# A change to a kernel

A Trainium2 kernel in raw Bass. Each change is traced through the code before it is run; then its result is given, and at the end why.

## The inputs

From the reference program:

~~~python
kernel_name = 'mk_gnn_ffn_d4_gnn_r32_3b1894'
~~~

The reference program's inputs, by name, type and shape:

~~~text
x: float32 [256, 768]
src: int32 [8192]
dst: int32 [8192]
edge_type_34: int32 [8192]
L0_gnn_W1: float32 [768, 6144]
L0_gnn_a_src1: float32 [8, 768]
L0_gnn_a_dst1: float32 [8, 768]
L0_gnn_b1: float32 [6144]
L0_gnn_W2: float32 [6144, 768]
L0_gnn_a_src2: float32 [1, 768]
L0_gnn_a_dst2: float32 [1, 768]
L0_gnn_b2: float32 [768]
L0_ffn_fc1_w: float32 [96, 768]
L0_ffn_fc1_b: float32 [96]
L0_ffn_fc2_w: float32 [768, 96]
L0_ffn_fc2_b: float32 [768]
L0_ffn_gate_pair: float32 [6, 2, 768]
L0_ffn_atom_in_w: float32 [5, 96, 768]
L0_ffn_atom_in_b: float32 [5, 96]
L0_ffn_atom_out_w: float32 [5, 768, 96]
L0_ffn_atom_out_b: float32 [5, 768]
L0_ffn_balance_bias: float32 [6, 2]
L1_gnn_W1: float32 [768, 6144]
L1_gnn_a_src1: float32 [8, 768]
L1_gnn_a_dst1: float32 [8, 768]
L1_gnn_b1: float32 [6144]
L1_gnn_W2: float32 [6144, 768]
L1_gnn_a_src2: float32 [1, 768]
L1_gnn_a_dst2: float32 [1, 768]
L1_gnn_b2: float32 [768]
L1_ffn_W1: float32 [512, 768]
L1_ffn_b1: float32 [512]
L1_ffn_W2: float32 [768, 512]
L1_ffn_b2: float32 [768]
L1_ffn_Wo: float32 [768, 768]
L1_ffn_bo: float32 [768]
L1_ffn_gamma: float32 [768]
L1_ffn_beta: float32 [768]
L2_gnn_W: float32 [768, 768]
L2_gnn_b: float32 [768]
L2_ffn_router_w: float32 [768, 8]
L2_ffn_router_b: float32 [8]
L2_ffn_w1: float32 [8, 768, 64]
L2_ffn_w2: float32 [8, 768, 64]
L2_ffn_w3: float32 [8, 64, 768]
L3_gnn_W_rel: float32 [34, 768, 768]
L3_gnn_W_root: float32 [768, 768]
L3_gnn_b_rgcn: float32 [768]
L3_gnn_W_gcn: float32 [768, 768]
L3_gnn_b_gcn: float32 [768]
L3_ffn_Wr: float32 [768, 8]
L3_ffn_br: float32 [8]
L3_ffn_W1: float32 [8, 768, 96]
L3_ffn_b1: float32 [8, 96]
L3_ffn_W2: float32 [8, 96, 768]
L3_ffn_b2: float32 [8, 768]
L3_ffn_ln_g: float32 [768]
L3_ffn_ln_b: float32 [768]
~~~

## The kernel

This version passes the check below. Parts that the changes do not touch are left out, as marked.

~~~python
from contextlib import ExitStack, contextmanager
import numpy as np
import concourse.bass as bass
from concourse import mybir
FP32 = mybir.dt.float32
BF16 = mybir.dt.bfloat16
FP32R = mybir.dt.float32r
INT32 = mybir.dt.int32
UINT32 = mybir.dt.uint32
ALU = mybir.AluOpType
ACT = mybir.ActivationFunctionType
AX = mybir.AxisListType
P = 128
N = 256
M = N // P
D = 768
K = D // P
E = 8192
ET = E // P
G = 4
RING = 3
HEADS = 8
REL = 34
HALF = D // 2
NONE = -1.0e30
LN_EPS = 1e-5
# ... lines 27 to 32 stand in the diff
EXP3, HID3 = 8, 96
class Steps:
    def __init__(self, eng, sem):
        self.eng, self.sem, self.base, self.n = eng, sem, 0, 0
    def __call__(self, ins):
        ins.then_inc(self.sem, 1)
        self.n += 1
        self.eng.wait_ge(self.sem, self.base + self.n)
    @contextmanager
    def loop(self, first, last, each):
        before = self.n
        with self.eng.Fori(first, last) as i:
            self.base, self.n = (i - first) * each + before, 0
            yield i
            assert self.n == each, self.n
        self.base, self.n = 0, before + (last - first) * each
def gnn_ffn_kernel(nc, t):
    ctx = ExitStack()
    with ctx:
        def sb(name, shape, dt=FP32):
            return ctx.enter_context(nc.sbuf_tensor(name, shape, dt))
        def sem(name):
            return ctx.enter_context(nc.semaphore(name))
        w_in = sb("w_in", [P, 2, 3, D])
# ... lines 57 to 59 left out
        xT_hi = sb("xT_hi", [P, K, N], FP32R)
        xT_lo = sb("xT_lo", [P, K, N], FP32R)
# ... lines 62 to 64 left out
        hid_lo = sb("hid_lo", [P, K, N], FP32R)
        z_b = sb("z_b", [P, K, N])
        h_sb = z_b[:, :, :].rearrange("p (m a) n -> p m (a n)", m=M)
# ... lines 68 to 76 stand in the diff
        hbias_bc = sb("hbias_bc", [P, D])
        b1c = sb("b1c", [P, 2, HEADS * K])
        sbias = sb("sbias", [P, 16])
        ident = sb("ident", [P, P])
        ones = sb("ones", [P, P])
        tril = sb("tril", [P, P])
        zero = sb("zero", [P, 512], BF16)
        zrow = sb("zrow", [P, N])
        iota = sb("iota", [P, N], BF16)
# ... lines 86 to 88 left out
        edge_f = sb("edge_f", [P, 3, ET])
        key = sb("key", [P, ET])
# ... lines 91 to 101 left out
        cnt = sb("cnt", [P, 2, M, N])
# ... lines 103 to 109 left out
        ct = scores_b
        prob = sb("prob", [P, M, N])
        alpha = sb("alpha", [P, M, N])
        aT_hi = sb("aT_hi", [P, M, N], FP32R)
        aT_lo = sb("aT_lo", [P, M, N], FP32R)
        small = sb("small", [P, 8])
# ... lines 116 to 127 left out
        rw_hi = sb("rw_hi", [P, K * 8], FP32R)
        rw_lo = sb("rw_lo", [P, K * 8], FP32R)
        rb = sb("rb", [P, 8])
# ... lines 131 to 140 stand in the diff
        cells = table.rearrange("r (n o) -> (r n) o", o=1)
        key_rows = nc.dram_tensor("key_rows", (ET // G, G * P), FP32, kind="Internal").ap()
        w_full = [sem("w_full_0"), sem("w_full_1")]
        w_row = [sem("w_row_0"), sem("w_row_1")]
        w_high = [sem("w_high_0"), sem("w_high_1")]
        w_low = [sem("w_low_0"), sem("w_low_1")]
        w_used = sem("w_used")
        ld_x, ld_edge, ld_const = sem("ld_x"), sem("ld_edge"), sem("ld_const")
        ld_a, ld_bias = sem("ld_a"), sem("ld_bias")
        ld_mid, ld_gate = sem("ld_mid"), sem("ld_gate")
        ld_ct = [sem("ld_ct0"), sem("ld_ct1")]
        zeroed, cleared = sem("zeroed"), sem("cleared")
        dve_step, pool_step, act_step = sem("dve_step"), sem("pool_step"), sem("act_step")
        consts = sem("consts")
        e_hot, e_used, e_cnt, e_mask = sem("e_hot"), sem("e_used"), sem("e_cnt"), sem("e_mask")
        b_same, b_first = sem("b_same"), sem("b_first")
        key_made, key_turned, key_kept, key_put, ld_key = [sem(s) for s in ("key_made", "key_turned", "key_kept", "key_put", "ld_key")]
        b_taken, b_turn, e_added = sem("b_taken"), sem("b_turn"), sem("e_added")
        e_cntT, e_deg, e_std, e_dinv = sem("e_cntT"), sem("e_deg"), sem("e_std"), sem("e_dinv")
        e_cntT_high, e_cntT_low = sem("e_cntT_high"), sem("e_cntT_low")
        seeded = sem("seeded")
        ln_var, ln_std, ln_xn, ln_t, ln_high, ln_low = [sem("ln_" + s) for s in ("var", "std", "xn", "t", "high", "low")]
        h_mm, h_kept, h_high, h_low = sem("h_mm"), sem("h_kept"), sem("h_high"), sem("h_low")
        scored, src_row, masked, exped, normed = [sem(s) for s in ("scored", "src_row", "masked", "exped", "normed")]
        aT_mm, aT_high, aT_low = sem("aT_mm"), sem("aT_high"), sem("aT_low")
        hid_high, hid_low = sem("hid_high"), sem("hid_low")
        att_mm, z_kept, z_neg, z_exp, elu = sem("att_mm"), sem("z_kept"), sem("z_neg"), sem("z_exp"), sem("elu")
        sum_mm, att2_mm, out_ready = sem("sum_mm"), sem("att2_mm"), sem("out_ready")
        f_mm = [sem(f"ffn{s}_mm") for s in range(4)]
        f_act = [sem(f"ffn{s}_act") for s in range(4)]
        f_dve = [sem(f"ffn{s}_dve") for s in range(4)]
# ... lines 172 to 181 stand in the diff
        SHAPES = {C_FFN0: (P, (3, 3), (ATOMS + 1) * FH), C_FFN0 + 1: (FH + 1, (3, 3), D), C_FFN1: (P, (3, 3), INNER),
                  C_FFN1 + 1: (P, (3, 1), D), C_FFN2: (P, (3, 3), INNER), C_FFN2 + 1: (P, (3, 3), INNER),
                  C_FFN2 + 2: (P, (3, 1), D), C_FFN3 + 1: (HID3 + 1, (3, 3), D), C_FFN3 + 2: (HID3 + 1, (1, 1), D)}
# ... lines 185 to 191 stand in the diff
        def flat(ap):
            return ap.rearrange("p a b -> p (a b)")
        NODE_BANKS = [[(3, 0, 512, 0), (5, 0, 256, 512)], [(6, 0, 512, 0), (7, 0, 256, 512)]]
        SUM_BANKS = [[(0, 0, 512, 0), (2, 0, 256, 512)], [(1, 0, 512, 0), (2, 256, 512, 512)]]
        TURNED = [(1, 2, 3), (2, 5, 4), (0, 1, 2), (2, 5, 4), (0, 1, 2), (0, 1, 2), (3, 4, 5), (4, 6, 7), (0, 1, 2)]
        SUMMED = [(0, SUM_BANKS[0][1]), (1, SUM_BANKS[1][1]), (0, SUM_BANKS[0][0]), (1, SUM_BANKS[1][0])]
# ... lines 198 to 204 stand in the diff
        def _(sp):
            sp.dma_start(x_sb[:, :, :], row_tiles(t["x"], P)).then_inc(ld_x, 16)
            for j, name in enumerate(("src", "dst", "edge_type_34")):
                sp.dma_start(edge_i[:, j, :], t[name]).then_inc(ld_edge, 16)
            def load(n, dram, shape=WHOLE):
                rows_, tiles, cols = shape
                even = rows_ - rows_ % 16
                for p in range(2):
                    part = row_tiles(dram, rows_)[:, p * tiles[0]:p * tiles[0] + tiles[p], :]
                    sp.wait_ge(w_high[p], n)
                    sp.wait_ge(w_low[p], n)
                    sp.dma_start(w_in[0:even, p, 0:tiles[p], 0:cols], part[0:even]).then_inc(w_full[p], 16)
                    if even < rows_:
                        sp.dma_start(w_in[even:rows_, p, 0:tiles[p], 0:cols], part[even:rows_]).then_inc(w_row[p], 16)
            def load_chunk(c, dram):
                load(nth(c), dram, SHAPES.get(c, WHOLE))
            def load_key(b):
                sp.wait_ge(b_same, b)
                sp.dma_start(flat(key_row[:, :, :]), key_rows[bass.ds(b, 1), :].rearrange("a n -> (a n)").partition_broadcast(P)).then_inc(ld_key, 16)
# ... lines 224 to 259 left out
        def _(pool):
            step = Steps(pool, pool_step)
            pool.memset(zrow[:, :], 0.0).then_inc(zeroed, 1)
            pool.memset(ones[:, :], 1.0).then_inc(consts, 1)
            pool.memset(zero[:, :], 0.0).then_inc(consts, 1)
            pool.memset(hat[:, :], 1.0).then_inc(w_used, 2)
            pool.memset(first[:, :], 0.0).then_inc(b_taken, 1)
            for p in range(2):
                pool.memset(small[:, p:p + 1], 0.0).then_inc(w_high[p], 1)
                pool.memset(small[:, 2 + p:3 + p], 0.0).then_inc(w_low[p], 1)
            step(pool.memset(ident[:, :], 0.0))
            step(pool.memset(tril[:, :], DUPLICATE + 1.0))
            pool.affine_select(out=ident[:, :], in_=ident[:, :], compare_op=ALU.not_equal, fill=1.0, base=0,
                               pattern=[[-1, P]], channel_multiplier=1).then_inc(consts, 1)
            pool.affine_select(out=tril[:, :], in_=tril[:, :], compare_op=ALU.is_gt, fill=1.0, base=0,
                               pattern=[[-1, P]], channel_multiplier=1).then_inc(consts, 1)
            pool.iota(iota[:, :], pattern=[[1, N]], base=0, channel_multiplier=0,
# ... lines 277 to 282 stand in the diff
                pool.wait_ge(e_added, b * (16 * G) + 16)
                pool.wait_ge(b_first, b + 1)
                pool.tensor_tensor(value[:, :], first[:, :], ones[:, 0:G], ALU.mult)
                step(pool.tensor_tensor(row_f[:, :], spill[:, bass.ds(b * G, G)], again[:, :], ALU.mult))
# ... lines 287 to 290 left out
            def add(b, g):
                pool.wait_ge(e_added, b * (16 * G) + (16 * g + 16))
                pool.sem_inc(b_turn, 1)
                pool.indirect_dma_start(
                    out=cells, out_offset=bass.IndirectOffsetOnAxis(ap=row_i[:, g:g + 1], axis=0),
                    in_=value[:, g:g + 1], in_offset=None, compute_op=ALU.add).then_inc(e_added, 16)
# ... lines 297 to 300 left out
            pool.wait_ge(consts, NCONST)
            step(pool.tensor_copy(dump_i[:, :], pcol[:, :]))
            pool.wait_ge(cleared, 16)
            pool.indirect_dma_start(
                out=cells, out_offset=bass.IndirectOffsetOnAxis(ap=dump_i[:, :], axis=0),
# ... lines 306 to 311 stand in the diff
                return pe.matmul(out, lhsT, rhs, start=start, stop=stop, **kw)
            def mm3(outs, lhsT, start, stop, **kw):
                for a in range(2):
                    for out, rhs in outs:
                        for b in range(2 - a):
                            last = mm(out, lhsT[a], rhs[b], start and a + b == 0, stop and a == 1, **kw)
                return last
            def part(hi, lo, *idx):
                return hi[idx], lo[idx]
            def weights(n):
                for p in range(2):
                    pe.wait_ge(w_low[p], n + 1)
            def chunk(c):
                weights(nth(c))
            def seed(banks):
                for b in banks:
                    last = mm(bank[b][:, :], zero[:, 0:P], zero[:, :], True, False, skip_group_check=True)
                return last
            def transposed(i):
                for m in range(M):
                    pe.wait_ge(ln_xn, 2 * i + m + 1)
                    for j in range(3):
                        for k in (2 * j, 2 * j + 1):
                            last = pe.transpose(bank[TURNED[i][j]][:, (k % 2) * N + m * P:(k % 2) * N + (m + 1) * P],
                                                xn[:, m, k * P:(k + 1) * P], ident[:, :])
                        if m == M - 1:
                            last.then_inc(ln_t, 1)
            def pair(mark, before, k):
                if k % 2 == 0:
                    pe.wait_ge(mark, before + k // 2 + 1)
            def nodes(m, banks, lhs, rhs, mark=None, before=0):
                n = len(lhs)
                for k in range(n):
                    if mark is not None:
                        pair(mark, before, k)
                    last = mm3([(bank[b][:, c0:c1], rhs(k, o, o + c1 - c0)) for (b, c0, c1, o) in banks[m]],
                               lhs[k], k == 0, k == n - 1)
                return last
            def add(m, lhs, rhs, end=False, mark=None, before=0):
                n = len(lhs)
                for k in range(n):
                    if mark is not None:
                        pair(mark, before, k)
                    last = mm3([(bank[b][:, c0:c1], rhs(k, o, o + c1 - c0)) for (b, c0, c1, o) in SUM_BANKS[m]],
                               lhs[k], False, end and k == n - 1, skip_group_check=True)
                return last
            def node_tile(hi, lo, m, ks):
                return [(hi[:, k, m * P:(m + 1) * P], lo[:, k, m * P:(m + 1) * P]) for k in range(ks)]
            def of_w(half, rows_=P):
                return lambda k, c0, c1: (w_hi[0:rows_, half, k, c0:c1], w_lo[0:rows_, half, k, c0:c1])
            def of_h(sm, c0, c1):
                return h_hi[:, sm, c0:c1], h_lo[:, sm, c0:c1]
# ... lines 364 to 377 left out
            def gat(layer, between=lambda: None):
                c0, n0, b0 = C_GAT[layer], NTH_GAT[layer], layer * HEADS
# ... lines 380 to 394 left out
                def down(h, n, i0, i1):
                    for i in range(i0, i1):
# ... lines 397 to 401 left out
                        last = mm3([(bank[b][:, c0_:c1], of_w(1)(k, o, o + c1 - c0_)) for (b, c0_, c1, o) in SUM_BANKS[m]],
                                   part(hid_hi, hid_lo, slice(0, P), k, slice(m * P, (m + 1) * P)), False,
                                   False, skip_group_check=True)
# ... lines 405 to 448 left out
                for m in range(M):
                    nodes(m, NODE_BANKS, [part(aT_hi, aT_lo, slice(0, P), sm, slice(m * P, (m + 1) * P)) for sm in range(M)],
                          of_h).then_inc(att2_mm, 1)
            pe.wait_ge(consts, NCONST)
            seed((0,)).then_inc(e_used, RING)
            transposed(0)
# ... lines 455 to 465 stand in the diff
                    for a in range(RING):
# ... lines 467 to 473 stand in the diff
            for k in range(K):
                pair(ln_low, 3, k)
                last = mm3([(bank[3][0:NCLS, 0:ATOMS * FH], of_w(0)(k, FH, (ATOMS + 1) * FH))],
                           part(xT_hi, xT_lo, slice(0, P), k, slice(0, NCLS)), k == 0, k == K - 1)
            last.then_inc(f_mm[0], 1)
            for k in range(K):
                last = mm3([(bank[4][0:FH, 0:N], part(xT_hi, xT_lo, slice(0, P), k))], of_w(0)(k, 0, FH), k == 0, k == K - 1)
            last.then_inc(w_used, 1)
# ... lines 482 to 490 left out
            mm(bank[5][0:FH + 1, 0:2 * NCLS], ones[0:NCLS, 0:FH + 1], flat(wdiag[:, :, :])).then_inc(f_mm[0], 1)
# ... lines 492 to 494 left out
            nodes(0, NODE_BANKS, [hid0[0]] + [(ZT[0][:, d * P:(d + 1) * P], ZT[1][:, d * P:(d + 1) * P]) for d in range(ATOMS)],
                  of_w(1, FH + 1)).then_inc(f_mm[0], 1)
            pe.wait_ge(e_cntT_low, 1)
            nodes(1, NODE_BANKS, [hid0[1]], of_w(1, FH + 1)).then_inc(w_used, 1)
# ... lines 499 to 517 left out
            def gcn(s, half, c):
                chunk(c)
                nodes(0, NODE_BANKS, node_tile(xT_hi, xT_lo, 0, K), of_w(half), ln_low, 12 + 9 * s).then_inc(g_mm, 1)
                nodes(1, NODE_BANKS, node_tile(xT_hi, xT_lo, 1, K), of_w(half)).then_inc(w_used, 1)
                pe.wait_ge(e_cntT_low, 1)
                pe.wait_ge(g_low, 2 * s + 2)
                for m in range(M):
                    nodes(m, NODE_BANKS, [part(cntT_hi, cntT_lo, slice(0, P), sm, slice(m * P, (m + 1) * P)) for sm in range(M)],
                          of_h).then_inc(g_out, 1)
            def router(s):
# ... lines 528 to 534 left out
                last.then_inc(f_mm[s], 1)
# ... lines 536 to 539 left out
            for half, banks in ((0, (3, 4)), (1, (5, 7))):
                chunk(C_FFN2 + half)
                for m, b in enumerate(banks):
                    for k in range(K):
# ... lines 544 to 549 stand in the diff
                    for m in range(M):
                        last = pe.transpose(bank[3 + j][:, (k % 2) * N + m * P:(k % 2) * N + (m + 1) * P],
                                            flat(neg_b[:, 2 * m:2 * m + 2, :])[:, k * P:(k + 1) * P], ident[:, :])
                last.then_inc(f_mm[2], 1)
            chunk(C_FFN2 + 2)
# ... lines 555 to 603 stand in the diff
                    for m in range(M):
                        last = pe.transpose(bank[3 + j][0:HID3 + 1, (e % 2) * N + m * P:(e % 2) * N + (m + 1) * P],
                                            ge[:, m, e, :], ident[:, :])
                last.then_inc(f_mm[3], 1)
            pe.wait_ge(f_dve[3], 7)
            chunk(C_FFN3 + 1)
# ... lines 610 to 616 stand in the diff
            act.dma_start(bias_bc[:, :], t["L0_gnn_b2"].partition_broadcast(P)).then_inc(ld_bias, 16)
            act.dma_start(b1c[:, 0, :], t["L0_gnn_b1"]).then_inc(ld_const, 16)
            act.dma_start(b1c[:, 1, :], t["L1_gnn_b1"]).then_inc(ld_const, 16)
# ... lines 620 to 623 left out
            def row_bc(out, dram, mark):
                act.dma_start(out, dram.partition_broadcast(P)).then_inc(mark, 16)
            def load_heads(layer, h):
                for j, a in enumerate(("a_src1", "a_dst1")):
                    row_bc(a_bc[:, j, :], t[f"L{layer}_gnn_{a}"][bass.ds(h, 1), :].rearrange("a n -> (a n)"), ld_a)
            def load_last(layer):
                for j, a in enumerate(("a_src2", "a_dst2")):
                    row_bc(a_bc[:, j, :], t[f"L{layer}_gnn_{a}"][0, :], ld_a)
# ... lines 632 to 648 stand in the diff
                    deviations[0] += 1
                    act.wait_ge(ln_var, deviations[0])
                    keep(std[:, m:m + 1], mv[:, m, 1:2], ln_std, ACT.Sqrt, bias=LN_EPS)
            def transposed(i):
                for j in range(3):
                    act.wait_ge(ln_t, 3 * i + j + 1)
                    keep(flat(xT_hi[:, 2 * j:2 * j + 2, :]), bank[TURNED[i][j]][:, :], ln_high)
# ... lines 656 to 662 left out
            def gat(layer, after):
                c0, n0, b0 = C_GAT[layer], NTH_GAT[layer], layer * HEADS
                def head(h, ahead, first_head=False, last_head=False):
                    u = h + 9 * layer
                    for m, banks in ((0, (5, 6)), (1, (3, 4))):
                        if m == 0:
                            act.wait_ge(h_mm, h + (HEADS * layer + 1))
                        else:
                            act.wait_ge(w_used, h * 2 + used(c0))
# ... lines 672 to 770 left out
            def gcn(s, c):
                act.wait_ge(e_dinv, 1)
                for m in range(M):
                    act.wait_ge(*((g_mm, s + 1) if m == 0 else (w_used, used(c))))
                    for out, mark in ((h_sb, g_kept), (h_hi, g_high)):
                        for (b, c0, c1, o) in NODE_BANKS[m]:
                            keep(out[:, m, o:o + c1 - c0], bank[b][:, c0:c1], mark, scale=dinv[:, m:m + 1])
# ... lines 778 to 790 left out
            act.wait_ge(w_used, used(C_FFN2))
# ... lines 792 to 794 left out
            for j in range(2):
                act.wait_ge(f_mm[2], 2 + j)
                keep(flat(hid_hi[:, 2 * j:2 * j + 2, :]), bank[3 + j][:, :], f_act[2])
            high_chunk(C_ROOT)
            for m in range(M):
                act.wait_ge(*((f_mm[2], 4) if m == 0 else (w_used, used(C_FFN2 + 2))))
# ... lines 801 to 804 left out
            keep(h_hi[:, :, :], xn[:, :, :], x_high)
            act.wait_ge(e_added, 16 * ET + 16)
            def load_counts(r, half):
                act.dma_start(ct[:, half, :, :], table[bass.ds(r * N, N), :].rearrange("(m p) n -> p m n", p=P))\
# ... lines 809 to 823 stand in the diff
            row_bc(rb[:, :], t["L3_ffn_br"], ld_mid)
            row_bc(hbias_bc[:, :], t["L3_ffn_b1"], ld_mid)
            row_bc(gamma_bc[:, :], t["L3_ffn_ln_g"], ld_mid)
# ... lines 827 to 839 left out
            for j in range(4):
                act.wait_ge(f_mm[3], 3 + j)
# ... lines 842 to 844 left out
        def _(dve):
            step = Steps(dve, dve_step)
            add_, mul, mx = ALU.add, ALU.mult, ALU.max
            def tt(out, a, b, op):
                return dve.tensor_tensor(out, a, b, op)
            def ts(out, a, s1, op0, s2=None, op1=None):
                return dve.tensor_scalar(out, a, s1, s2, op0, op1) if op1 is not None else dve.tensor_scalar(out, a, s1, None, op0)
            def dot(out, a, b, acc, op0=mul, op1=add_):
                return dve.tensor_tensor_reduce(out=out, in0=a, in1=b, scale=1.0, scalar=0.0, op0=op0, op1=op1, accum_out=acc)
            def low_of(out, whole, high_, mark):
                tt(out, whole, high_.bitcast(FP32), ALU.subtract).then_inc(mark, 1)
            def low(n, half, shape=WHOLE, parts=(0, 1)):
                rows_, tiles, cols = shape
                for p in parts:
                    dve.wait_ge(w_high[p], n + 1)
                    low_of(w_lo[0:rows_, half, 3 * p:3 * p + tiles[p], 0:cols], w_in[0:rows_, p, 0:tiles[p], 0:cols],
                           w_hi[0:rows_, half, 3 * p:3 * p + tiles[p], 0:cols], w_low[p])
            def low_chunk(c, parts=(0, 1)):
                low(nth(c), c % 2, SHAPES.get(c, WHOLE), parts)
# ... lines 864 to 887 left out
            def transposed(i):
                for j in range(3):
                    dve.wait_ge(ln_high, 3 * i + j + 1)
                    low_of(flat(xT_lo[:, 2 * j:2 * j + 2, :]), bank[TURNED[i][j]][:, :], flat(xT_hi[:, 2 * j:2 * j + 2, :]), ln_low)
# ... lines 892 to 944 left out
            def gat(layer):
                c0, n0 = C_GAT[layer], NTH_GAT[layer]
# ... lines 947 to 987 left out
            dve.wait_ge(consts, NCONST)
            dve.wait_ge(ld_x, 16)
            for m in range(M):
                normalise(m)
            turned(0, bias=0)
# ... lines 993 to 1006 stand in the diff
                for a in range(RING):
                    one_hot(i * RING + a, a)
# ... lines 1009 to 1016 stand in the diff
            last.then_inc(e_mask, 1)
            dve.wait_ge(e_mask, 1)
# ... lines 1019 to 1022 left out
            dve.wait_ge(ln_xn, 2 * 1 + 1)
# ... lines 1024 to 1026 left out
            dve.tensor_reduce(deg[:, :], cnt[:, 0, :, :], AX.X, add_).then_inc(e_deg, 1)
# ... lines 1028 to 1072 left out
            def ffn0_out(m):
                dve.wait_ge(*((f_mm[0], 3) if m == 0 else (w_used, used(C_FFN0 + 1))))
# ... lines 1075 to 1082 left out
            def affine_out(m, bias):
# ... lines 1084 to 1091 left out
                return dve.scalar_tensor_tensor(x_sb[:, m, :], h_sb[:, m, :], rstd[:, m:m + 1], x_sb[:, m, :], mul, add_)
            turned(3)
            low_chunk(C_FFN1 + 1, parts=(1,))
            for j in range(2):
# ... lines 1096 to 1101 stand in the diff
            low_chunk(C_GCN2)
            dve.wait_ge(ld_mid, LD_MID[1])
            plus_beta()
            for m in range(M):
                dve.wait_ge(*((f_mm[1], 4) if m == 0 else (w_used, used(C_FFN1 + 2))))
# ... lines 1107 to 1115 left out
            def gcn_out(s):
                def stream(m):
                    dve.wait_ge(g_out, 2 * s + m + 1)
                    for (b, c0, c1, o) in NODE_BANKS[m]:
                        xs = x_sb[:, m, o:o + c1 - c0]
# ... lines 1121 to 1137 left out
            def route(s):
                dve.wait_ge(f_mm[s], 1)
# ... lines 1140 to 1142 left out
                tt(lg[:, 1, :, :], lg[:, 0, :, :], bc(lg[:, 15, :, 0:1]), ALU.subtract).then_inc(f_dve[s], 1)
# ... lines 1144 to 1153 left out
            dve.wait_ge(w_used, used(C_FFN2 + 1))
# ... lines 1155 to 1157 left out
            for m in range(M):
                hm = flat(neg_b[:, 2 * m:2 * m + 2, :]).rearrange("p (e h) -> p e h", e=EXP2)
                last = tt(hm, hm, lg[:, 7, m, :].unsqueeze(2).to_broadcast([P, EXP2, HID2]), mul)
            last.then_inc(f_dve[2], 1)
            for j in range(2):
# ... lines 1163 to 1168 stand in the diff
                normalise(m)
# ... lines 1170 to 1200 stand in the diff
            low_chunk(C_FFN3 + 1)
            gcn_out(1)
            turned(8)
# ... lines 1204 to 1214 left out
            for m in range(M):
                dve.wait_ge(*((f_mm[3], 2) if m == 0 else (w_used, used(C_FFN3))))
# ... lines 1217 to 1276 left out
~~~

## The check

Each version is built for the chip and then run in the instruction-level simulator with its race detector on. The run must end, and the outputs must be finite and agree with the reference within bounds. A version can fail by a data race, a semaphore race, a deadlock, NaN or inf, wrong values, a read of memory that it has not written, or a refusal by the build. The simulator fills memory that was never written with NaN and refuses most reads of bytes that still belong to an earlier tile. The race detector takes semaphore waits and drains, with what follows from them, as order. Queue order serves between TensorE's matmuls and transposes, except in the row-tile case below; on another engine it does not order a compute instruction's write after an earlier compute instruction's read, whatever the distance. It also counts as data races, when nothing orders them, two engines on one PSUM bank and 32-partition quadrant, reads included; two matmuls from different row tiles of one tiling mode into one bank and quadrant; and two Pool instructions in which different Q7 cores both read or both write the same 16 partitions, the cores being counted from each operand's start partition. A wait on an engine's compute instruction covers its earlier compute instructions. Most reads of SBUF or PSUM bytes last written under another tensor's name are refused, padding included.

## Change 1, to the kernel above

~~~diff
--- before.py
+++ after.py
@@ -27,6 +27,7 @@
 DUMP = REL * N * N
 ROWS = REL * N + 2 * N
 DUPLICATE = 256.0
+EXACT = 4096.0
 NCLS, ATOMS, FH = 6, 5, 96
 INNER = 512
 EXP2, HID2 = 8, 64
@@ -68,9 +69,9 @@
         neg_b = sb("neg_b", [P, K, N])
         xn = neg_b[:, :, :].rearrange("p (m a) n -> p m (a n)", m=M)
         b1_head = sb("b1_head", [P, K])
-        spare = sb("spare", [P, 1552])
+        spare = sb("spare", [P, RING * G * (N + REL) // 2])
         junk = spare[:, 0:D]
-        ge = spare[:, :].rearrange("p (m e h) -> p m e h", m=M, e=EXP3)
+        ge = spare[:, 0:M * EXP3 * (HID3 + 1)].rearrange("p (m e h) -> p m e h", m=M, e=EXP3)
         a_bc = sb("a_bc", [P, 2, D])
         gamma_bc, beta_bc = a_bc[:, 0, :], a_bc[:, 1, :]
         bias_bc = sb("bias_bc", [P, D])
@@ -131,10 +132,20 @@
         lg = sb("lg", [P, 16, M, 8])
         outb = spare[:, 0:D].bitcast(BF16).rearrange("p (m n) -> p m n", m=M)
         deg = sb("deg", [P, M])
+        rdeg = sb("rdeg", [P, M, REL])
+        rinv = sb("rinv", [P, M, REL])
+        rsel = sb("rsel", [P, M, REL])
+        rtmp = sb("rtmp", [P, M, REL])
+        many = sb("many", [P, 4])
+        rstar = sb("rstar", [P, 2])
+        xinv = sb("xinv", [P, M])
+        widx = sb("widx", [P, K])
+        xrow_f = sb("xrow_f", [P, K + M])
+        xrow_i = sb("xrow_i", [P, K + M], UINT32)
         sd = sb("sd", [P, M])
-        def batches(buf):
-            return buf[:, 0:RING * G * N // 2].bitcast(BF16).rearrange("p (a g n) -> p a g n", a=RING, g=G)
-        all_src, all_dst = batches(spare), batches(a_bc[:, :, :].rearrange("p a n -> p (a n)"))
+        def batches(buf, n):
+            return buf[:, 0:RING * G * n // 2].bitcast(BF16).rearrange("p (a g n) -> p a g n", a=RING, g=G)
+        all_src, all_dst = batches(spare, N + REL), batches(a_bc[:, :, :].rearrange("p a n -> p (a n)"), N)
         hrow = prob[0:FH + 1, 0, :]
         bank = [ctx.enter_context(nc.psum_tensor(f"bank{i}", [P, 512], FP32)) for i in range(8)]
         table = nc.dram_tensor("table", (ROWS, N), FP32, kind="Internal").ap()
@@ -172,10 +183,12 @@
         atoms_kept, atoms_t = sem("atoms_kept"), sem("atoms_t")
         g_mm, g_kept, g_high, g_low, g_out = [sem("gcn_" + s) for s in ("mm", "kept", "high", "low", "out")]
         rw_high, rw_low = sem("rw_high"), sem("rw_low")
-        r_norm, r_t, r_thigh, r_tlow, r_mm, r_high, r_low = [sem("rel_" + s) for s in ("norm", "t", "thigh", "tlow", "mm", "high", "low")]
+        r_count, r_mm, r_high, r_low, r_out, r_acc = [sem("rel_" + s) for s in ("count", "mm", "high", "low", "out", "acc")]
+        x_many, x_type, x_rows, x_ready = [sem(s) for s in ("x_many", "x_type", "x_rows", "x_ready")]
+        w_gathered, ld_excess = [sem("w_gathered_0"), sem("w_gathered_1")], sem("ld_excess")
         x_high, x_low = sem("x_high"), sem("x_low")
         stored = sem("stored")
-        C_GAT, C_FFN0, C_FFN1, C_GCN2, C_FFN2, C_ROOT, C_REL, C_GCN3, C_FFN3 = (0, 20), 18, 38, 41, 42, 45, 46, 80, 81
+        C_GAT, C_FFN0, C_FFN1, C_GCN2, C_FFN2, C_ROOT, C_REL, C_GCN3, C_FFN3 = (0, 20), 18, 38, 41, 42, 45, 46, 81, 82
         def nth(c):
             return c - 1 if c < C_GAT[1] else c - 3
         NTH_GAT = (0, 18)
@@ -185,7 +198,7 @@
         WHOLE = (P, (3, 3), D)
         def used(c):
             return c + 3
-        NCONST = 7
+        NCONST = 8
         LD_MID = {1: 16 * 3, 2: 16 * 6, 3: 16 * 11}
         def row_tiles(dram, n):
             return dram.rearrange("(k p) n -> p k n", p=n)
@@ -198,7 +211,8 @@
         HT3 = [[flat(ap[0:HID3 + 1, 2 * j:2 * j + 2, :]) for ap in (hid_hi, hid_lo)] for j in range(3)] + \
               [[ap[0:HID3 + 1, 0, 0:512] for ap in (h_hi, h_lo)]]
         ZT = [flat(ap[0:FH + 1, 2:6, :])[:, 0:ATOMS * P] for ap in (hid_hi, hid_lo)]
-        REL_A = [alpha, prob]
+        REL_C = [aT_hi, aT_lo]
+        REL_BANKS = [[(0, 0, 512, 0), (2, 0, 256, 512)], [(1, 0, 512, 0), (6, 0, 256, 512)]]
         REL_T = [(hid_hi, hid_lo), (xT_hi, xT_lo)]
         block = ctx.enter_context(nc.Block())
         @block.sync
@@ -277,6 +291,8 @@
                       allow_small_or_imprecise_dtypes=True).then_inc(consts, 1)
             pool.iota(pcol[:, :], pattern=[[0, 1]], base=DUMP, channel_multiplier=1,
                       allow_small_or_imprecise_dtypes=True).then_inc(consts, 1)
+            pool.iota(widx[:, :], pattern=[[P, K]], base=0, channel_multiplier=1,
+                      allow_small_or_imprecise_dtypes=True).then_inc(consts, 1)
             pool.iota(iota8[:, :], pattern=[[1, 8]], base=-8, channel_multiplier=0,
                       allow_small_or_imprecise_dtypes=True).then_inc(consts, 1)
             def index(b):
@@ -306,6 +322,24 @@
                 in_=zrow[:, 0:1], in_offset=None, compute_op=ALU.add).then_inc(e_added, 16)
             with step.loop(0, ET // G, 3) as b:
                 batch(b)
+            pool.wait_ge(x_rows, 1)
+            pool.tensor_copy(xrow_i[:, :], xrow_f[:, :]).then_inc(x_ready, 1)
+            pool.wait_ge(x_ready, 1)
+            n = nth(C_REL + REL)
+            for p in range(2):
+                pool.wait_ge(w_high[p], n)
+                pool.wait_ge(w_low[p], n)
+                for k in range(3):
+                    pool.indirect_dma_start(
+                        out=w_in[:, p, k, :], out_offset=None, in_=t["L3_gnn_W_rel"],
+                        in_offset=bass.IndirectOffsetOnAxis(ap=xrow_i[:, 3 * p + k:3 * p + k + 1], axis=0)).then_inc(w_gathered[p], 16)
+                if p == 0:
+                    pool.wait_ge(e_added, 16 * ET + 16)
+                    pool.wait_ge(r_count, REL - 1)
+                    for m in range(M):
+                        pool.indirect_dma_start(
+                            out=ct[:, 0, m, :], out_offset=None, in_=table,
+                            in_offset=bass.IndirectOffsetOnAxis(ap=xrow_i[:, K + m:K + m + 1], axis=0)).then_inc(ld_excess, 16)
         @block.tensor
         def _(pe):
             def mm(out, lhsT, rhs, start=True, stop=True, **kw):
@@ -455,11 +489,12 @@
             def count():
                 pe.wait_ge(key_made, 1)
                 pe.transpose(bank[7][0:ET, 0:P], key[:, :], ident[:, :]).then_inc(key_turned, 1)
+                seed((1,))
                 def count_batch(b, a):
                     pe.wait_ge(e_hot, b + 1)
                     for g in range(G):
                         for m in range(M):
-                            last = mm(bank[0][:, m * N:(m + 1) * N], all_dst[:, a, g, m * P:(m + 1) * P], all_src[:, a, g, :],
+                            last = mm(bank[m][:, 0:N + REL], all_dst[:, a, g, m * P:(m + 1) * P], all_src[:, a, g, :],
                                       False, False, skip_group_check=True)
                     last.then_inc(e_used, 1)
                 with pe.Fori(0, ET // G // RING) as i:
@@ -467,7 +502,9 @@
                         count_batch(i * RING + a, a)
                 for a in range(ET // G % RING):
                     count_batch(ET // G // RING * RING + a, a)
-                mm(bank[0][:, :], zero[:, 0:P], zero[:, :], False, True, skip_group_check=True).then_inc(e_cnt, 1)
+                for m in range(M):
+                    last = mm(bank[m][:, :], zero[:, 0:P], zero[:, :], False, True, skip_group_check=True)
+                last.then_inc(e_cnt, 1)
             gat(0, count)
             transposed(1)
             chunk(C_FFN0)
@@ -544,6 +581,8 @@
                         last = mm3([(bank[b][:, :], of_w(half)(k, 0, INNER))], part(xT_hi, xT_lo, slice(0, P), k, slice(m * P, (m + 1) * P)),
                                    k == 0, k == K - 1)
                 last.then_inc(w_used, 1)
+            pe.wait_ge(x_many, 1)
+            mm(bank[1][:, 0:2], ones[:, :], many[:, 0:2]).then_inc(x_type, 1)
             pe.wait_ge(f_dve[2], 2)
             for j in range(2):
                 for k in (2 * j, 2 * j + 1):
@@ -555,49 +594,62 @@
             nodes(0, NODE_BANKS, node_tile(hid_hi, hid_lo, 0, INNER // P), of_w(0), f_dve[2], 2).then_inc(f_mm[2], 1)
             nodes(1, NODE_BANKS, node_tile(hid_hi, hid_lo, 1, INNER // P), of_w(0)).then_inc(w_used, 1)
             transposed(6)
-            seed((0, 1, 2))
+            def product(m, lhs, half, mark=None, before=0):
+                for k in range(K):
+                    if mark is not None:
+                        pair(mark, before, k)
+                    last = mm3([(bank[b][:, c0:c1], of_w(half)(k, o, o + c1 - c0)) for (b, c0, c1, o) in REL_BANKS[m]],
+                               lhs[k], k == 0, k == K - 1)
+                return last
             chunk(C_ROOT)
-            add(0, node_tile(xT_hi, xT_lo, 0, K), of_w(1), mark=ln_low, before=18)
-            add(1, node_tile(xT_hi, xT_lo, 1, K), of_w(1)).then_inc(w_used, 1)
-            def turn_rel(r, half):
-                pe.wait_ge(r_norm, r + 1)
-                for sm in range(M):
-                    for m in range(M):
-                        last = pe.transpose(bank[7][:, sm * N + m * P:sm * N + (m + 1) * P], REL_A[half][:, m, sm * P:(sm + 1) * P], ident[:, :])
-                last.then_inc(r_t, 1)
-            def mean(r):
-                pe.wait_ge(r_tlow, r + 1)
+            pe.wait_ge(x_rows, 1)
+            product(0, node_tile(xT_hi, xT_lo, 0, K), 1, ln_low, 18).then_inc(r_out, 1)
+            product(1, node_tile(xT_hi, xT_lo, 1, K), 1).then_inc(w_used, 1)
+            def mean(r, half):
+                pe.wait_ge(r_count, r + 1)
                 for j in range(3):
                     for k in (2 * j, 2 * j + 1):
                         for sm in range(M):
-                            last = mm3([(bank[3 + j][:, (k % 2) * N:(k % 2 + 1) * N], part(aT_hi, aT_lo, slice(0, P), sm))],
-                                       of_h(sm, k * P, (k + 1) * P), sm == 0, sm == M - 1)
+                            for b, h in enumerate(of_h(sm, k * P, (k + 1) * P)):
+                                last = mm(bank[3 + j][:, (k % 2) * N:(k % 2 + 1) * N], h, REL_C[half][:, sm, :],
+                                          sm + b == 0, sm + b == 2)
                     last.then_inc(r_mm, 1)
-            def relation(r, half, ahead=True, end=False):
-                if ahead:
-                    turn_rel(r + 1, 1 - half)
+            def excess():
+                pe.wait_ge(r_count, REL + 1)
+                for j in range(3):
+                    for k in (2 * j, 2 * j + 1):
+                        for sm in range(M):
+                            for b, h in enumerate(of_h(sm, k * P, (k + 1) * P)):
+                                last = mm(bank[3 + j][:, (k % 2) * P:(k % 2 + 1) * P], h, REL_C[0][:, sm, 0:P],
+                                          sm + b == 0, sm + b == 2)
+                    last.then_inc(r_mm, 1)
+            def relation(r, half, following):
                 pe.wait_ge(r_low, r * 3 + 3)
                 weights(r + nth(C_REL))
-                add(0, node_tile(*REL_T[half], 0, K), of_w(half), end)
-                if ahead:
-                    mean(r + 1)
-                add(1, node_tile(*REL_T[half], 1, K), of_w(half), end).then_inc(w_used, 1)
-            turn_rel(0, 0)
+                pe.wait_ge(r_acc, r * 2 + 1)
+                product(0, node_tile(*REL_T[half], 0, K), half).then_inc(r_out, 1)
+                following()
+                pe.wait_ge(r_acc, r * 2 + 2)
+                product(1, node_tile(*REL_T[half], 1, K), half).then_inc(w_used, 1)
             pe.wait_ge(x_low, 1)
-            mean(0)
+            mean(0, 0)
             with pe.Fori(0, REL // 2 - 1) as i:
-                relation(i * 2, 0)
-                relation(i * 2 + 1, 1)
-            relation(REL - 2, 0)
-            relation(REL - 1, 1, False, True)
+                relation(i * 2, 0, lambda: mean(i * 2 + 1, 1))
+                relation(i * 2 + 1, 1, lambda: mean(i * 2 + 2, 0))
+            relation(REL - 2, 0, lambda: mean(REL - 1, 1))
+            relation(REL - 1, 1, excess)
+            pe.wait_ge(r_low, REL * 3 + 3)
+            weights(REL + nth(C_REL))
+            pe.wait_ge(r_acc, REL * 2 + 1)
+            product(0, node_tile(*REL_T[0], 0, K), 0).then_inc(w_used, 1)
             transposed(7)
-            gcn(1, 0, C_GCN3)
+            gcn(1, 1, C_GCN3)
             transposed(8)
             router(3)
             chunk(C_FFN3)
-            nodes(0, NODE_BANKS, node_tile(xT_hi, xT_lo, 0, K), of_w(1)).then_inc(f_mm[3], 1)
+            nodes(0, NODE_BANKS, node_tile(xT_hi, xT_lo, 0, K), of_w(0)).then_inc(f_mm[3], 1)
             pe.wait_ge(f_dve[3], 1)
-            nodes(1, NODE_BANKS, node_tile(xT_hi, xT_lo, 1, K), of_w(1)).then_inc(w_used, 1)
+            nodes(1, NODE_BANKS, node_tile(xT_hi, xT_lo, 1, K), of_w(0)).then_inc(w_used, 1)
             pe.wait_ge(f_dve[3], 3)
             for j in range(4):
                 for e in (2 * j, 2 * j + 1):
@@ -610,7 +662,7 @@
             chunk(C_FFN3 + 2)
             for m in range(M):
                 last = nodes(m, NODE_BANKS, [[ap[:, (e % 2) * N + m * P:(e % 2) * N + (m + 1) * P] for ap in HT3[e // 2]] for e in range(EXP3)],
-                             lambda e, a, b: of_w(e // K, HID3 + 1)(e if e < K else (e - K) * 3, a, b))
+                             lambda e, a, b: of_w(1 - e // K, HID3 + 1)(e if e < K else (e - K) * 3, a, b))
                 last.then_inc(w_used, 1)
         @block.scalar
         def _(act):
@@ -632,17 +684,17 @@
             def keep(out, ps, mark, func=ACT.Copy, **kw):
                 act.activation(out, ps, func, **kw).then_inc(mark, 1)
             odd_rows = [0, 0]
-            def high(n, free, half, shape=WHOLE, parts=(0, 1)):
+            def high(n, free, half, shape=WHOLE, parts=(0, 1), loaded=None):
                 rows_, tiles, cols = shape
                 act.wait_ge(w_used, free)
                 for p in parts:
-                    act.wait_ge(w_full[p], n * 16)
+                    act.wait_ge(w_full[p], (n if loaded is None else loaded) * 16)
                     if rows_ % 16:
                         odd_rows[p] += 16
                         act.wait_ge(w_row[p], odd_rows[p])
                     keep(w_hi[0:rows_, half, 3 * p:3 * p + tiles[p], 0:cols], w_in[0:rows_, p, 0:tiles[p], 0:cols], w_high[p])
             def high_chunk(c):
-                high(nth(c), used(c - 2), c % 2, SHAPES.get(c, WHOLE))
+                high(nth(c), used(c - 2), c % 2, SHAPES.get(c, WHOLE), loaded=nth(c) - (1 if c > C_REL + REL else 0))
             deviations = [0]
             def deviation(*tiles):
                 for m in tiles:
@@ -809,15 +861,25 @@
                    .then_inc(ld_ct[half], 16)
             load_counts(0, 0)
             load_counts(1, 1)
-            with act.Fori(0, REL // 2) as i:
+            def round_means(r, half, more):
+                if more:
+                    act.wait_ge(r_count, r + 1)
+                    load_counts(r + 2, half)
+                high(r + nth(C_REL), r + used(C_REL - 2), half)
+                for j in range(3):
+                    act.wait_ge(r_mm, r * 3 + (j + 1))
+                    keep(flat(REL_T[half][0][:, 2 * j:2 * j + 2, :]), bank[3 + j][:, :], r_high)
+            with act.Fori(0, REL // 2 - 1) as i:
                 for half in range(2):
-                    act.wait_ge(r_t, i * 2 + (half + 1))
-                    keep(flat(aT_hi[:, :, :]), bank[7][:, :], r_thigh)
-                    load_counts(i * 2 + (half + 2), half)
-                    high(i * 2 + (nth(C_REL) + half), i * 2 + (used(C_REL - 2) + half), half)
-                    for j in range(3):
-                        act.wait_ge(r_mm, i * 6 + (3 * half + j + 1))
-                        keep(flat(REL_T[half][0][:, 2 * j:2 * j + 2, :]), bank[3 + j][:, :], r_high)
+                    round_means(i * 2 + half, half, True)
+            for r in (REL - 2, REL - 1):
+                round_means(r, r % 2, False)
+            for p in range(2):
+                act.wait_ge(w_gathered[p], 48)
+                high(REL + nth(C_REL), REL + used(C_REL - 2), 0, parts=(p,), loaded=REL + nth(C_REL) - 1)
+            for j in range(3):
+                act.wait_ge(r_mm, REL * 3 + (j + 1))
+                keep(REL_T[0][0][:, 2 * j:2 * j + 2, 0:P], bank[3 + j][:, 0:N].rearrange("p (k n) -> p k n", k=2), r_high)
             high_chunk(C_GCN3)
             transposed(7)
             act.dma_start(rw[:, :].rearrange("p (k e) -> p k e", k=K), row_tiles(t["L3_ffn_Wr"], P)).then_inc(ld_mid, 16)
@@ -993,14 +1055,16 @@
             low(1, 0)
             dve.wait_ge(ld_edge, 48)
             step(dve.tensor_copy(edge_f[:, :, :], edge_i[:, :, :]))
-            step(dve.scalar_tensor_tensor(key[:, :], edge_f[:, 2, :], float(N), edge_f[:, 1, :], mul, add_))
-            dve.scalar_tensor_tensor(key[:, :], key[:, :], float(N), edge_f[:, 0, :], mul, add_).then_inc(key_made, 1)
+            step(dve.scalar_tensor_tensor(key[:, :], edge_f[:, 2, :], float(N), edge_f[:, 0, :], mul, add_))
+            dve.scalar_tensor_tensor(key[:, :], key[:, :], float(N), edge_f[:, 1, :], mul, add_).then_inc(key_made, 1)
             dve.wait_ge(key_made, 1)
             step(ts(spill[:, :], key[:, :], -1.0, mul, pcol[:, 0:1], add_))
             def one_hot(b, a):
                 dve.wait_ge(e_used, b + 1)
+                tt(all_src[:, a, :, N:N + REL], iota[:, 0:REL].unsqueeze(1).to_broadcast([P, G, REL]),
+                   edge_f[:, 2, bass.ds(b * G, G)].unsqueeze(2).to_broadcast([P, G, REL]), ALU.is_equal)
                 for g in range(G):
-                    for j, out in ((0, all_src), (1, all_dst)):
+                    for j, out in ((0, all_src[:, :, :, 0:N]), (1, all_dst)):
                         last = dve.tensor_scalar(out[:, a, g, :], iota[:, :], edge_f[:, j, bass.ds(b * G + g, 1)], None, ALU.is_equal)
                 last.then_inc(e_hot, 1)
             with dve.Fori(0, ET // G // RING) as i:
@@ -1009,8 +1073,10 @@
             for a in range(ET // G % RING):
                 one_hot(ET // G // RING * RING + a, a)
             dve.wait_ge(e_cnt, 1)
-            for j in range(2):
-                last = dve.tensor_copy(flat(cnt[:, j, :, :]), bank[0][:, :])
+            for m in range(M):
+                for j in range(2):
+                    dve.tensor_copy(cnt[:, j, m, :], bank[m][:, 0:N])
+                last = dve.tensor_copy(rdeg[:, m, :], bank[m][:, N:N + REL])
             step(last)
             for m in range(M):
                 last = tt(cnt[:, 0, m, m * P:(m + 1) * P], cnt[:, 0, m, m * P:(m + 1) * P], ident[:, :], add_)
@@ -1096,6 +1162,18 @@
                 dve.wait_ge(f_act[1], 4 * j + 4)
                 low_of(hid_lo[:, 2 * j:2 * j + 2, :], z_b[:, 2 * j:2 * j + 2, :], hid_hi[:, 2 * j:2 * j + 2, :], f_dve[1])
             low_chunk(C_FFN1 + 2)
+            step(ts(flat(rsel[:, :, :]), flat(rdeg[:, :, :]), EXACT, ALU.is_gt))
+            step(ts(flat(rinv[:, :, :]), flat(rdeg[:, :, :]), 1.0, mx))
+            step(dve.reciprocal(flat(rinv[:, :, :]), flat(rinv[:, :, :])))
+            for m in range(M):
+                last = dot(rtmp[:, m, :], rsel[:, m, :], rinv[:, m, :], xinv[:, m:m + 1])
+            step(last)
+            for m in range(M):
+                last = dot(rtmp[:, m, :], rsel[:, m, :], iota[:, 0:REL], many[:, 2 + m:3 + m])
+            step(last)
+            step(tt(many[:, 2:3], many[:, 2:3], many[:, 3:4], add_))
+            ts(many[:, 0:1], many[:, 2:3], float(D), mul)
+            ts(many[:, 1:2], many[:, 2:3], float(N), mul).then_inc(x_many, 1)
             for j in range(3):
                 dve.wait_ge(f_act[1], 8 + 4 * j + 4)
                 low_of(xT_lo[:, 2 * j:2 * j + 2, :], neg_b[:, 2 * j:2 * j + 2, :], xT_hi[:, 2 * j:2 * j + 2, :], f_dve[1])
@@ -1163,6 +1241,10 @@
                 dve.wait_ge(f_act[2], 4 + j)
                 low_of(flat(hid_lo[:, 2 * j:2 * j + 2, :]), bank[3 + j][:, :], flat(hid_hi[:, 2 * j:2 * j + 2, :]), f_dve[2])
             low_chunk(C_ROOT)
+            dve.wait_ge(x_type, 1)
+            step(dve.tensor_copy(rstar[:, :], bank[1][:, 0:2]))
+            tt(xrow_f[:, 0:K], widx[:, :], rstar[:, 0:1].to_broadcast([P, K]), add_)
+            tt(xrow_f[:, K:K + M], widx[:, 0:M], rstar[:, 1:2].to_broadcast([P, M]), add_).then_inc(x_rows, 1)
             for m in range(M):
                 dve.wait_ge(f_act[2], 7 + 2 * m)
                 step(dve.scalar_tensor_tensor(x_sb[:, m, :], outb[:, m, :], lg[:, 4, m, 0:1], x_sb[:, m, :], mul, add_))
@@ -1170,31 +1252,69 @@
             turned(6, bias=3)
             dve.wait_ge(x_high, 1)
             low_of(h_lo[:, :, :], xn[:, :, :], h_hi[:, :, :], x_low)
-            def shares(half, landed):
+            def counts(half, landed):
                 dve.wait_ge(ld_ct[half], landed)
-                step(dve.tensor_reduce(small[:, 0:M], ct[:, half, :, :], AX.X, add_))
-                step(ts(small[:, 2:4], small[:, 0:M], 1.0, mx))
-                step(dve.reciprocal(small[:, 4:6], small[:, 2:4]))
-                for m in range(M):
-                    last = ts(REL_A[half][:, m, :], ct[:, half, m, :], small[:, 4 + m:5 + m], mul)
-                last.then_inc(r_norm, 1)
-            shares(0, 16)
-            with step.loop(0, REL // 2, 6) as i:
+                ts(flat(REL_C[half][:, :, :]), flat(ct[:, half, :, :]), EXACT, ALU.min).then_inc(r_count, 1)
+            def excess(landed):
+                dve.wait_ge(ld_excess, landed)
+                step(ts(flat(prob[:, :, :]), flat(ct[:, 0, :, :]), -EXACT, add_, 0.0, mx))
+                tt(REL_C[0][:, :, 0:P], prob[:, :, 0:P], prob[:, :, P:N], add_).then_inc(r_count, 1)
+            def summed(u, m):
+                dve.wait_ge(*((r_out, u + 1) if m == 0 else (w_used, u + used(C_ROOT))))
+            def root(m):
+                summed(0, m)
+                for (b, c0, c1, o) in REL_BANKS[m]:
+                    last = tt(xn[:, m, o:o + c1 - c0], bank[b][:, c0:c1], hbias_bc[:, o:o + c1 - c0], add_)
+                last.then_inc(r_acc, 1)
+            def weighted(m, banks, weight):
+                for (b, c0, c1, o) in banks:
+                    xs = xn[:, m, o:o + c1 - c0]
+                    last = dve.scalar_tensor_tensor(xs, bank[b][:, c0:c1], weight, xs, mul, add_)
+                return last
+            def accumulate(r, m):
+                summed(r + 1, m)
+                weighted(m, REL_BANKS[m], rinv[:, m, bass.ds(r, 1)]).then_inc(r_acc, 1)
+            def mean_low(r, half):
+                for j in range(3):
+                    dve.wait_ge(r_high, r * 3 + (j + 1))
+                    low_of(flat(REL_T[half][1][:, 2 * j:2 * j + 2, :]), bank[3 + j][:, :],
+                           flat(REL_T[half][0][:, 2 * j:2 * j + 2, :]), r_low)
+            counts(0, 16)
+            low(nth(C_REL), 0)
+            mean_low(0, 0)
+            counts(1, 16)
+            for m in range(M):
+                root(m)
+                dve.wait_ge(r_acc, m + 1)
+            low(nth(C_REL) + 1, 1)
+            accumulate(0, 0)
+            mean_low(1, 1)
+            with dve.Fori(1, REL // 2) as i:
                 for half in range(2):
-                    dve.wait_ge(r_thigh, i * 2 + (half + 1))
-                    low_of(flat(aT_lo[:, :, :]), bank[7][:, :], flat(aT_hi[:, :, :]), r_tlow)
-                    low(i * 2 + (nth(C_REL) + half), half)
-                    shares(1 - half, i * 16 + (16 + 16 * half))
-                    for j in range(3):
-                        dve.wait_ge(r_high, i * 6 + (3 * half + j + 1))
-                        low_of(flat(REL_T[half][1][:, 2 * j:2 * j + 2, :]), bank[3 + j][:, :],
-                               flat(REL_T[half][0][:, 2 * j:2 * j + 2, :]), r_low)
+                    r = i * 2 + half
+                    counts(half, i * 16 + 16)
+                    dve.wait_ge(r_acc, r * 2 - 1)
+                    accumulate(r - 2, 1)
+                    low(r + nth(C_REL), half)
+                    accumulate(r - 1, 0)
+                    mean_low(r, half)
+            excess(16 * M)
+            dve.wait_ge(r_acc, REL * 2 - 1)
+            accumulate(REL - 2, 1)
+            low(nth(C_REL) + REL, 0)
+            accumulate(REL - 1, 0)
+            for j in range(3):
+                dve.wait_ge(r_high, REL * 3 + (j + 1))
+                low_of(REL_T[0][1][:, 2 * j:2 * j + 2, 0:P], bank[3 + j][:, 0:N].rearrange("p (k n) -> p k n", k=2),
+                       REL_T[0][0][:, 2 * j:2 * j + 2, 0:P], r_low)
+            accumulate(REL - 1, 1)
             low_chunk(C_GCN3)
-            dve.wait_ge(w_used, used(C_REL + REL - 1))
-            for m in range(M):
-                for (b, c0, c1, o) in SUM_BANKS[m]:
-                    last = tt(xn[:, m, o:o + c1 - c0], bank[b][:, c0:c1], hbias_bc[:, o:o + c1 - c0], add_)
-                last.then_inc(ln_xn, 1)
+            dve.wait_ge(r_acc, REL * 2 + 2)
+            dve.wait_ge(w_used, used(C_REL + REL))
+            for m in range(M):
+                weighted(m, REL_BANKS[0], xinv[:, m:m + 1]).then_inc(ln_xn, 1)
+            transposed(7)
+            low_chunk(C_FFN3)
             transposed(7)
             low_chunk(C_FFN3)
             gcn_low(1)
~~~

### Trace

1. Hunks in order.
- Constants: `EXACT`.
- `spare` becomes 3*4*290/2 = 1740 fp32; `ge` is sliced to 1552.
- New small SBUF tiles: `rdeg`, `rinv`, `rsel`, `rtmp`, `many`, `rstar`, `xinv`, `widx`, `xrow_f`, `xrow_i`. `all_src` is widened to 290 columns.
- Semaphores: `r_norm/r_t/r_thigh/r_tlow` go; `r_count`, `r_out`, `r_acc`, `x_*`, `w_gathered`, `ld_excess` come. `C_GCN3`=81, `C_FFN3`=82, `NCONST`=8.
- `REL_C` = aT_hi/aT_lo; `REL_BANKS` = banks 0,2 and 1,6.
- Pool: `widx` iota, gathers into `w_in` and `ct`.
- PE: counting in banks 0 and 1, `x_type` product, per-relation products, `excess`, halves swapped at the end.
- ACT: `high(loaded=)`, `round_means`.
- DVE: key order, relation one-hot, `rdeg`, reciprocals, `xrow_f`, relation loop rewritten, tail with `transposed(7)` and `low_chunk(C_FFN3)`.

2. Counting. `seed((0,))` stands before and `seed((1,))` is added, so both banks have clear-then-set bits before `start=False` matmuls. 290 fp32 columns fit in 512. `transposed(0)` used bank 1 earlier; is it still being read? `TURNED[0]` is (1,2,3), read by ACT and DVE. PE's `count_batch` waits `e_hot`, but the seed itself precedes that; `gat(0, count)` calls it from left-out lines, so the ordering there cannot be seen. No finding is drawn.

3. Key. The new key is type*N*N + src*N + dst, and the table row is r*N+src. The loaded tile then has src on partitions and dst in the free dimension, so `mean` uses it as the moving operand with h stationary: output is D by dst. That equals the transposed mean before its scaling by 1/degree, which `node_tile(*REL_T...)` uses as stationary. Scaling by 1/degree is per dst, and `rinv[:, m, r]` has dst on partitions from `all_dst` as the stationary operand. Consistent.

4. Weight numbering. nth(46)=43, so the gathered matrix is n = 34+43 = 77 = nth(80). Pool waits `w_high[p]` and `w_low[p]` ≥ 77, reached after load 76 is split. ACT takes it with `loaded=76`, plus `w_gathered[p]` ≥ 48 = 3 gathers of 16. C_GCN3: nth = 78, `loaded` 77, since one load was gathered and SP's own load waits `w_high` ≥ 78. Halves: 81%2=1, 82%2=0, 83%2=1, 84%2=0. PE uses `gcn(1, 1, ...)`, `of_w(0)`, `of_w(1 - e // K)`, with e=6,7 in half 0. Agrees.

5. Relation loop: can it block? PE: root product(0) gives `r_out`=1, product(1) gives `w_used`. `mean(0,0)` waits `r_count` ≥ 1, met by `counts(0, 16)`. DVE: `mean_low(0,0)`, `counts(1,16)` (`r_count`=2), root(0), root(1) (`r_acc`=2). PE `relation(0)`: `r_low` ≥ 3, `r_acc` ≥ 1, product(0), `mean(1)` with `r_count` ≥ 2, `r_acc` ≥ 2, product(1). DVE `accumulate(0,0)` waits `r_out` ≥ 2: met.
Trip i=1, half=0, r=2: `counts(0, 32)`; ACT loaded r=2 after `r_count` ≥ 1. `dve.wait_ge(r_acc, 3)`, `accumulate(0,1)`, then `accumulate(1,0)`, whose `r_out` ≥ 3 comes from `relation(1)`, needing `r_low` ≥ 6 and `r_acc` ≥ 3, both already given. No cycle.
Last: `r_count` reaches 34 and then 35 with `excess(32)`; PE's `excess` waits 35. `r_acc` ends at 2+68=70 = `REL * 2 + 2`. PE waits 69 before the excess product, met by `accumulate(33,0)`.

6. Bank ordering there. Banks 3 to 5 are rewritten by `mean(r+1)` only after `r_low` ≥ 3r+3, with DVE reading after ACT's `r_high`. Banks 0,2 are rewritten after `r_acc` ≥ 2r+1; banks 1,6 after 2r+2. `x_type` uses bank 1, and the root product waits `x_rows`, issued after DVE's stepped copy of bank 1. Closed by `pe.wait_ge(x_rows, 1)`.

7. Pool's gather of `ct[:, 0]` waits `r_count` ≥ 33, so `counts` of r=32 has finished reading half 0. ACT loads only halves up to r=33. Writer and reader are ordered by `ld_excess` ≥ 32.

8. DVE tail. The new text reads `weighted(m, REL_BANKS[0], xinv...)`, then `+ transposed(7)`, `+ low_chunk(C_FFN3)`, and then the context lines `transposed(7)`, `low_chunk(C_FFN3)`, `gcn_low(1)`. Is the pair really run twice? The hunk header says 69 new lines; counting them with both pairs gives 69. The old text had one pair. So DVE runs `transposed(7)` twice.

9. What does the second one do? It waits `ln_high` ≥ 22..24, already met, so nothing holds it. It reads banks `TURNED[7]` = (4, 6, 7) and writes all of `xT_lo`, incrementing `ln_low` again.
Meanwhile PE's `gcn(1, 1, C_GCN3)` waits `ln_low` from 12+9 = 21: thresholds 22, 23, 24, met by the first `transposed(7)`. PE then reads `xT_lo` in `nodes(0)` and `nodes(1)`, and `nodes(1, NODE_BANKS, ...)` writes banks 6 and 7.

10. Does anything between the two DVE passes order PE first? Only the first `low_chunk(C_FFN3)`: nth = 79, waiting `w_high[p]` ≥ 80. ACT's copy for that chunk waits `w_used` ≥ used(80) = 83, raised by the excess product before `gcn(1)`. GCN's own increment is the one after. So no wait covers the GCN matmuls. DVE writes `xT_lo` with PE reading it unordered, and DVE reads banks 6 and 7 with PE writing them unordered. The PSUM page of the Trainium skill says hardware does not arbitrate such bank sharing; it raises a collision.

11. The second `low_chunk(C_FFN3)` also rewrites `w_lo` half 0 and adds one extra to `w_low[p]`. PE's `weights(nth(C_FFN3))` is met by the first pass, so its reads race too. Later, PE's wait for chunk 83 is `w_low` ≥ 81, already met before that chunk's low half is written, and SP's `w_low` guard loosens by one. Extra counts only release waits, so a hang does not follow.

12. Weighing. The relation rewrite holds in the printed lines. The repeated tail leaves `xT_lo` and banks 6 and 7 unordered between DVE and PE on every schedule; wrong values would be a consequence met later. The forecast is a data race reported by the detector.

Verdict before the run: it fails with a data race (chance of passing: 4 in 100).

### Result

The version failed with a data race.

~~~text
RaceCondition: Single-core race (core 0)
WRITE(xT_lo) without proper synchronization with prior op READ(xT_lo) which is PE instruction #7238, but this WRITE is only synchronized with PE instructions through #7232.
Prior Instruction I-2762 :  PE Matmult out=[dt.float32@bank5_set:[[512, 128], [1, 256]]] in=[dt.float32r@w_hi_set+5120:[[9216, 128], [1, 256]], dt.float32r@xT_lo_set:[[1536, 128], [1, 128]]] start_tensor_calc=False stop_tensor_calc=False tile_size=(128, 128) tile_position=(0, 0) 
Current Instruction I-5507 : DVE TensorTensor wait:S[ln_high]>=22 out=[dt.float32r@xT_lo_set:[[1536, 128], [1, 512]]] in=[dt.float32@bank4_set:[[512, 128], [1, 512]], dt.float32@xT_hi_set:[[1536, 128], [1, 512]]] op=AluOpType.subtract  update:S[ln_low]++1
~~~

## Trying a fix

Step 10 found this fault. DVE I-5507, waiting `ln_high` ≥ 22 and reading bank4, is the first operation of the repeated `transposed(7)`. Its write of `xT_lo` meets PE I-2762, a GCN `nodes(0)` matmul into bank5, #7238 against #7232. The duplicated pair must go.

~~~diff
--- before.py
+++ after.py
@@ -1316,6 +1316,4 @@
             transposed(7)
             low_chunk(C_FFN3)
-            transposed(7)
-            low_chunk(C_FFN3)
             gcn_low(1)
             low_chunk(C_FFN3 + 1)
~~~

One pair leaves `xT_lo`, banks 4, 6 and 7 and `w_lo` half 0 written or read once, before the GCN matmuls that wait on them. `ln_low` and `w_low` return to the counts that `transposed(8)` and chunks 83 and 84 expect. The relation loop was already simulated to its end. What remains is the unexecuted tail, with its swapped halves, and the numeric bounds; both look sound in the printed lines. Chance of passing: 90 in 100.

The patched version passed the check.

The run confirms that the duplicated pair was the fault; the patched version was not run on a chip. Removing it cures the fault, adds no wait, and gives up nothing of the change. The forecast's "before the GCN matmuls that wait on them" is false for `w_lo` half 0: those matmuls use half 1, and half 0 serves `C_FFN3`. The swapped halves ran only together with the rest.

## Why change 1 failed

The rule is the check's: a write after another engine's read needs order from semaphore waits and drains, with what follows from them, that covers the read. Before the change, one `transposed(7)` stood here, and it came before the GCN reads it released.

On a chip, colliding reads of banks 6 and 7 mostly return wrong data, and a late read would put GCN sums less `xT_hi` into `xT_lo`. Not run.

The trace in hindsight. The forecast was right. Steps 8 to 10 decided it, and they hold. One claim of step 11 is false: PE's `C_FFN3` reads do not race with the second `low_chunk(C_FFN3)`. Before those reads PE waits `g_low` >= 4 inside `gcn(1, 1, C_GCN3)`, and DVE's `gcn_low(1)` stands after the second pass, so they are ordered. Step 2 left open bank 1 after `transposed(0)`, which rests on left-out lines; the patched version keeps `seed((1,))` and passes, so the detector found no race there. That run likewise bears out the relation rewrite of steps 3 to 7 in the simulator. The bank 6 and 7 conflict of step 10 and the extra `w_low` count of step 11 come from the same repeated pair, and the patched version has neither.

To carry over. When a rewritten block ends against unchanged context, read the joined text for calls made twice. A repeated step whose absolute semaphore thresholds are already met waits for nothing, so check which readers its first run released.
